# A change to a kernel

A Trainium2 kernel in raw Bass. Each change is traced through the code before it is run; then its result is given, and at the end why.

## The inputs

From the reference program:

~~~python
kernel_name = 'mk_metaformer_d1_conv_nhwc256_r2_977fab'
~~~

The reference program's inputs, by name, type and shape:

~~~text
x: float32 [4, 32, 32, 128]
L0_conv_w_offset: float32 [3, 3, 128, 27]
L0_conv_b_offset: float32 [27]
L0_conv_filt: float32 [128, 128, 3, 3]
L0_ffn_gate_w: float32 [128, 8]
L0_ffn_gate_b: float32 [8]
L0_ffn_W1: float32 [8, 128, 256]
L0_ffn_b1: float32 [8, 256]
L0_ffn_W2: float32 [8, 256, 128]
L0_ffn_b2: float32 [8, 128]
~~~

## The kernel

This version passes the check below. Parts that the changes do not touch are left out, as marked.

~~~python
from contextlib import ExitStack
import concourse.bass as bass
from concourse import mybir
F32 = mybir.dt.float32
BF16 = mybir.dt.bfloat16
I32 = mybir.dt.int32
U32 = mybir.dt.uint32
ALU = mybir.AluOpType
ACT = mybir.ActivationFunctionType
AX_X = mybir.AxisListType.X
P = 128
IMAGES, SIDE = 4, 32
C = 128
TAPS = 9
OFFS = 3 * TAPS
TILE = 4
TILES = SIDE // TILE
BANDS = IMAGES * SIDE // TILE
BPI = BANDS // IMAGES
REACH = 2
HALO = REACH + 1
WIN = TILE + 2 * HALO
Q = WIN * WIN
PADDED = SIDE + 2 * HALO
# ... lines 25 to 33 left out
TT = TILE * TILE
UNITS = [4, 4, 1]
GROUPS = [2, 3, 3]
EXPERTS, HID = 8, 256
HALVES = HID // P
BLOCK = 256
SUBS = BLOCK // P
IDLE = P * BANDS + BLOCK
REGION_BITS = 13
REGION = 1 << REGION_BITS
# ... lines 44 to 49 stand in the diff
RING = 4
SP_PADS = EXPERTS // 2
GB = 4
BACK = 4
T_RANK, T_REGION, T_THRESH = 0, EXPERTS, 2 * EXPERTS
T_TRI = T_THRESH + P * BANDS // BLOCK
T_BLK = T_TRI + EXPERTS * EXPERTS
T_BLKROW = T_BLK + BLOCKS
T_COLS = T_BLKROW + BLOCKS
# ... lines 59 to 62 left out
SLOW_LINKS = 55
# ... lines 64 to 101 left out
def program(nc, x_rows, x_tiles, w_offset, b_offset, filt, gate_w, gate_b, experts,
            rel, fold, base, ident, before, table, dest, padding, out):
    with ExitStack() as ctx:
        def sb(name, shape, dt=F32):
            return ctx.enter_context(nc.sbuf_tensor(name, shape, dt))
        def sem(name):
            return ctx.enter_context(nc.semaphore(name))
# ... lines 109 to 114 left out
        ident_sb = sb("ident_sb", [P, P])
        before_f = sb("before_f", [P, P])
        before_sb = sb("before_sb", [P, P], BF16)
        every_sb = sb("every_sb", [P, P], BF16)
        table_sb = sb("table_sb", [P, T_COLS])
# ... lines 120 to 129 left out
        ones = sb("ones", [P, 1])
        warm = sb("warm", [P, 1])
# ... lines 132 to 151 left out
        S = sb("S", [Q, 2, TAPS * P])
# ... lines 153 to 178 left out
        both = sb("both", [P, 2, EXPERTS], BF16)
        seen = sb("seen", [P, 2, EXPERTS], BF16)
        place = sb("place", [P, EXPERTS])
        placed = sb("placed", [P, 2, EXPERTS])
        slot_f = sb("slot_f", [P, 2])
        slot = sb("slot", [P, 2, 2], U32)
        payload = sb("payload", [P, 2, 2, ROW])
        e_all = sb("e_all", [P, BANDS, EXPERTS])
        e_sum = sb("e_sum", [P, BANDS])
        share = sb("share", [P, 2, BANDS])
# ... lines 189 to 200 stand in the diff
        w_blk = sb("w_blk", [P, RING, WROW])
        rows_in = sb("rows_in", [P, RING, SUBS, ROW])
        to = sb("to", [P, RING, SUBS], I32)
        rowsT = sb("rowsT", [C, RING, BLOCK])
        hid = sb("hid", [P, RING, HALVES, BLOCK])
        y = sb("y", [P, RING, SUBS, C])
        y_back = wide[:, 0:BACK * 2 * GB * C].rearrange("p (r b c2 c) -> p r b c2 c", r=BACK, c2=2, b=GB)
        res = sb("res", [P, BACK, GB, C])
        bank = [ctx.enter_context(nc.psum_tensor(f"bank{n}", [P, 512], F32)) for n in range(8)]
        S_ = {}
        for name in (
# ... lines 212 to 214 left out
            "offs_ready mask_ready near_ready near_psum far_ready dve_stat8 dve_hat dve_stat dve_rstd dve_slow prod_ready "
            "dist_ready S_psum S_ready "
# ... lines 217 to 223 stand in the diff
            "stored_0 stored_1 stored_2 stored_3"
        ).split():
# ... lines 226 to 231 left out
        def band_loop(eng, step):
            for b in range(HEAD):
                step(b, b % 2, b // 2 + 1)
            with eng.Fori(0, STRIDES) as i:
                for place in range(STRIDE):
                    step(i * STRIDE + (HEAD + place), place % 2, i * 2 + ((HEAD + place) // 2 + 1))
            for b in range(TAIL, BANDS):
                step(b, b % 2, b // 2 + 1)
        def no_band(b):
            return isinstance(b, int) and not 0 <= b < BANDS
        def settle(eng):
            eng.sem_inc(s.settled, 1)
        def block_at(turn, place):
# ... lines 245 to 258 stand in the diff
            return isinstance(turn, int) and turn * RING + place == 0
        def is_last(turn, place):
            return isinstance(turn, int) and turn * RING + place == BLOCKS - 1
        rows_arrived = (s.rows_in_0, s.rows_in_1, s.rows_in_2, s.rows_in_3)
        w_arrived = (s.w_in_0, s.w_in_1, s.w_in_2, s.w_in_3)
# ... lines 264 to 267 left out
        def image_rows(m):
            return x_nat[:, m * BPI:(m + 1) * BPI, :]
# ... lines 270 to 276 stand in the diff
            eng.wait_ge(s.far_ready, 1)
            return eng.value_load(far[0:1, 0:1], min_val=0, max_val=1)
        def at_least(eng, semaphore, value):
            if not isinstance(value, int) or value > 0:
                eng.wait_ge(semaphore, value)
        @block.sync
        def _(sp):
# ... lines 284 to 294 left out
            def store_lines(m, first, n, stored):
                lo = HALO + m * PITCH + TILE * first
                sp.wait_ge(s.xn_ready, m * BPI + first + n)
                sp.dma_start(lines[lo:lo + TILE * n].rearrange("(b r) j c -> (r j) b c", r=TILE),
                             image_rows(m)[:, first:first + n, :]).then_inc(stored, 16)
# ... lines 300 to 313 left out
            def pad_image():
                flat = xpad.rearrange("m r w c -> (m r w c)")
                row, edge = PADDED * C, HALO * C
                rest = HALO * row - edge
                for m in range(IMAGES):
                    first = m * PADDED * row + HALO * row - edge
# ... lines 320 to 326 left out
                for m in range(IMAGES):
                    cells = xpad[m, HALO:HALO + SIDE, HALO:HALO + SIDE, :].rearrange("(b r) (t d) c -> r d t b c",
                                                                                     r=TILE, d=TILE)
                    for r in range(TILE):
                        for d in range(TILE):
                            first = SIDE * r + TILES * d
# ... lines 333 to 348 left out
            sp.dma_start(routed[IDLE_ROW:IDLE_ROW + BLOCK, :].rearrange("(j p) w -> p j w", p=P),
                         padding_sb[:, :, :].bitcast(F32)).then_inc(s.idle_written, 16)
# ... lines 351 to 354 left out
            with sp.If(flag):
                pad_image()
                with sp.Fori(0, BANDS) as b:
                    sp.wait_ge(s.base_free, b + 1)
                    sp.dma_start(base_sb[:, :], base[b]).then_inc(s.base_loaded, 16)
            with sp.Else():
                for b in range(2, BPI):
                    load_windows(b, b % 2, 0, TILE * b)
# ... lines 363 to 371 stand in the diff
                    min_val=0, max_val=IDLE_ROW)
                return rows
            def load_weights(turn, place, row):
                i, slot, uses = block_at(turn, place)
                expert = nc.s_assert_within(row >> REGION_BITS, 0, EXPERTS - 1)
                at_least(sp, s.y_done, i - (RING - 1))
                sp.dma_start(w_blk[:, slot, :], w_all[:, expert, :]).then_inc(w_arrived[slot], 16)
            def load_rows(turn, place, row):
                i, slot, uses = block_at(turn, place)
                at_least(sp, s.rowsT_psum, i - (RING - 1))
# ... lines 382 to 409 stand in the diff
            back = result[0:2 * P * BANDS, :].rearrange("(p g n) d -> p g (n d)", p=P, n=2 * GB)
            out_v = out.rearrange("p (g b) c -> p g (b c)", b=GB)
# ... lines 412 to 420 left out
            for slot in range(BACK):
                sp.wait_ge(stored[slot], 16 * (BANDS // GB // BACK))
        @block.gpsimd
        def _(pool):
# ... lines 425 to 427 left out
            nc.gpsimd.memset(ones[:, :], 1.0).then_inc(s.zeroed, 1)
            nc.gpsimd.memset(xnT[:, :, :, :], 0.0).then_inc(s.zeroed, 1)
            nc.gpsimd.memset(eps_t[:, :], LN_T_EPS).then_inc(s.zeroed, 1)
            nc.gpsimd.memset(every_sb[:, :], 1.0).then_inc(s.zeroed, 1)
            nc.gpsimd.memset(seen[:, 0, :], 0.0).then_inc(s.zeroed, 1)
# ... lines 433 to 514 left out
        def _(act):
# ... lines 516 to 526 left out
            def std_image(m):
                act.wait_ge(s.stats8, m * BPI + BPI)
                bands = slice(m * BPI, (m + 1) * BPI)
# ... lines 530 to 546 left out
            def mask_image(m):
                act.wait_ge(s.offs_ready, m + 1)
                bands = slice(m * BPI, (m + 1) * BPI)
# ... lines 550 to 574 left out
            def evacuate_samples(b, par, g):
                at_least(act, s.e_psum, b - 1)
                act.wait_ge(s.samp_psum, b * 3 + g + 1)
                nc.scalar.activation(
                    sample_view(par, g),
                    bank[5 + (par + g) % 2][:, 0:GROUPS[g] * TAPS * TT].rearrange(
                        "c (t k p) -> c t k p", k=TAPS, p=TT), ACT.Copy).then_inc(s.samp_act, 1)
            def std_band(b, par):
                act.wait_ge(s.mean1_ready, b + 1)
                nc.scalar.activation(sd1[:, par:par + 1], mv1[:, par, 1:2], ACT.Sqrt,
                                     bias=eps_t[:, :]).then_inc(s.std1_ready, 1)
# ... lines 586 to 591 stand in the diff
                mask_image(m)
            act.wait_ge(s.warmed, 1)
            nc.scalar.activation(warm[:, :], ones[:, :], ACT.Sqrt).then_inc(s.warmed, 1)
            flag = is_far(act)
            with act.If(flag):
                with act.Fori(0, BANDS // 2) as i:
                    for par in range(2):
                        b = i * 2 + par
                        for k in range(TAPS):
                            act.wait_ge(s.g_psum, b * TAPS + k + 1)
                            nc.scalar.activation(samp[:, par, k, :], bank[k % 2][:, 0:P], ACT.Copy
# ... lines 603 to 608 stand in the diff
                    more = not known or b + 1 < BANDS
# ... lines 610 to 613 left out
                    if not known or b >= 2:
                        evacuate_tokens(b - 2, par)
                    evacuate_samples(b, par, 0)
                    if not known or b >= 1:
                        std_band(b - 1, 1 - par)
                    evacuate_samples(b, par, 1)
# ... lines 620 to 652 stand in the diff
                for j in range(GB):
                    second = y_back[:, g % BACK, j, 1, :]
                    nc.scalar.activation(second, second, ACT.Copy, scale=share[:, 1, g * GB + j:g * GB + j + 1]
                                         ).then_inc(s.scaled, 1)
        @block.vector
        def _(dve):
            def stats_image(m):
                bands = range(m * BPI, (m + 1) * BPI)
                for b in bands:
# ... lines 662 to 665 left out
                    last = nc.vector.bn_stats(st8[:, b, :], x_nat[:, b, :])
                last.then_inc(s.dve_stat8, 1)
# ... lines 668 to 670 left out
            def normalise_image(m):
                bands = range(m * BPI, (m + 1) * BPI)
                dve.wait_ge(s.std8, m + 1)
                nc.vector.reciprocal(rs8[:, bands[0]:bands[-1] + 1], sd8[:, bands[0]:bands[-1] + 1]).then_inc(s.rstd8, 1)
                dve.wait_ge(s.rstd8, m + 1)
                for b in bands:
                    nc.vector.tensor_scalar(x_nat[:, b, :], x_nat[:, b, :], mv8[:, b, 0:1],
                                            rs8[:, b:b + 1], ALU.subtract, ALU.mult).then_inc(s.xn_ready, 1)
            def offsets_image(m):
                dve.wait_ge(s.fold_psum, m * 2 + 2)
                bands = slice(m * BPI, (m + 1) * BPI)
# ... lines 682 to 745 left out
            def choose(b, par, link):
# ... lines 747 to 767 left out
                elif link == 4:
                    nc.vector.tensor_tensor(both[:, par, :], chosen[:, par, 0, :], chosen[:, par, 1, :], ALU.add
                                            ).then_inc(s.route, 1)
                else:
                    at_least(dve, s.place_psum, b)
                    nc.vector.tensor_tensor(seen[:, 1 - par, :], seen[:, par, :], both[:, par, :], ALU.add
                                            ).then_inc(s.route, 1)
            def place_rows(b, par, link):
                if no_band(b):
                    return
                if link == 0:
                    dve.wait_ge(s.place_psum, b + 1)
                    nc.vector.tensor_tensor(place[:, :], bank[3][:, 0:EXPERTS],
                                            table_sb[:, T_REGION:T_REGION + EXPERTS], ALU.add).then_inc(s.place_ready, 1)
                elif link == 1:
                    dve.wait_ge(s.place_ready, b + 1)
# ... lines 784 to 786 left out
                elif link == 2:
                    dve.wait_ge(s.placed_ready, b + 1)
                    at_least(dve, s.slot_ready, b)
                    nc.vector.tensor_reduce(slot_f[:, :], placed[:, :, :], AX_X, ALU.add).then_inc(s.slot_f_ready, 1)
                else:
                    dve.wait_ge(s.slot_f_ready, b + 1)
                    if not isinstance(b, int) or b >= 2:
                        dve.wait_ge((s.scat_even, s.scat_odd)[par],
                                    (b // 2) * 32 if isinstance(b, int) else (b - par) * 16)
                    nc.vector.tensor_copy(slot[:, par, :], slot_f[:, :]).then_inc(s.slot_ready, 1)
# ... lines 797 to 802 stand in the diff
            dve.wait_ge(s.early_loaded, 16 * N_EARLY)
# ... lines 804 to 807 left out
            for b in range(2):
                for link in range(4):
# ... lines 810 to 819 left out
            with dve.If(flag):
                def gathered_band(b, par):
                    n = [0]
                    def link(ins, total=SLOW_LINKS):
# ... lines 824 to 865 left out
                    gathered_band(b, b)
# ... lines 867 to 873 stand in the diff
                    place_rows(b - 3, other, 0)
                    hats(b + 2, par, 1)
                    place_rows(b - 3, other, 1)
                    hats(b + 2, par, 2)
# ... lines 878 to 883 stand in the diff
                    choose(b - 2, par, 1)
# ... lines 885 to 890 left out
                band_loop(dve, step)
# ... lines 892 to 896 left out
                normalise(b, 1)
# ... lines 898 to 945 stand in the diff
                if not isinstance(i, int):
                    settle(dve)
                at_least(dve, sent[slot], uses * (16 * SUBS))
                if not isinstance(i, int):
                    settle(dve)
                nc.vector.tensor_copy(to[:, slot, :].unsqueeze(2), rows_in[:, slot, :, C:C + 1].bitcast(I32)
                                      ).then_inc(s.to_ready, 1)
            def finish(turn, place):
                i, slot, uses = block_at(turn, place)
                dve.wait_ge(s.y_psum2, i + 1)
                at_least(dve, sent[slot], uses * (16 * SUBS))
                b2_row = w_blk[:, slot, WROW - C:].unsqueeze(1).broadcast_to([P, SUBS, C])
                nc.vector.tensor_tensor(y[:, slot, :, :], bank[slot][:, BLOCK:2 * BLOCK].rearrange(
                    "p (j c) -> p j c", c=C), b2_row, ALU.add).then_inc(s.y_done, 1)
            def block_step(turn, place):
                finish(turn, place)
                if not is_last(turn, place):
# ... lines 963 to 968 stand in the diff
                dve.wait_ge(back_arrived[group_slot], 16 * (uses + 1))
                at_least(dve, stored[group_slot], 16 * uses)
                for j in range(GB):
                    b = g * GB + j
                    nc.vector.scalar_tensor_tensor(res[:, group_slot, j, :], y_back[:, group_slot, j, 0, :], share[:, 0, b:b + 1],
                                                   x1[:, b, :], ALU.mult, ALU.add).then_inc(s.res_step, 1)
# ... lines 975 to 979 left out
        def _(pe):
            pe.wait_ge(s.early_loaded, 16 * N_EARLY)
            pe.wait_ge(s.zeroed, N_CLEARED)
            def transpose_image(m):
                at_least(pe, s.xnT_ready, m * 2)
                for b in range(BPI):
                    pe.wait_ge(s.xn_ready, m * BPI + b + 1)
                    last = nc.tensor.transpose(bank[b // 4][:, (b % 4) * P:(b % 4 + 1) * P],
                                               x_nat[:, m * BPI + b, :], ident_sb[:, :])
                    if b % 4 == 3:
                        last.then_inc(s.xnT_psum, 1)
            def convolve(m, h):
                pe.wait_ge(s.xnT_ready, m * 2 + 2)
                at_least(pe, s.conv_ready, (m * 2 + h - 1) * 4)
                for k in range(TAPS):
                    g = (k + h) % 4
                    last = nc.tensor.matmul(
# ... lines 997 to 1000 left out
            def fold_groups(m, h):
# ... lines 1002 to 1004 left out
                for b in range(4):
                    c0 = (4 * h + b) * OFFS
                    last = nc.tensor.matmul(bank[5][:, c0:c0 + OFFS], conv_sb[:, h, b * P:(b + 1) * P], fold_sb[:, :],
                                            start=True, stop=True)
                last.then_inc(s.fold_psum, 1)
            def transpose_hats(b, par, u):
# ... lines 1011 to 1013 left out
                for i in range(UNITS[u]):
                    last = nc.tensor.transpose(
# ... lines 1016 to 1031 left out
            for m in range(IMAGES):
                last = nc.tensor.matmul(bank[6][0:1, 0:1], near_n[:, m:m + 1], ones[:, :],
                                        start=(m == 0), stop=(m == IMAGES - 1))
            last.then_inc(s.near_psum, 1)
            def sample(b, par, loads, g):
# ... lines 1037 to 1041 left out
                for i in range(GROUPS[g]):
                    t = sum(GROUPS[:g]) + i
                    last = nc.tensor.matmul(bank[5 + (par + g) % 2][:, i * TAPS * TT:(i + 1) * TAPS * TT],
                                            xwin[:, par, t, :], weights[:, t], start=True, stop=True)
                last.then_inc(s.samp_psum, 1)
            FIRST_TAPS = 5
            def project(b, par, taps):
                if taps[0] == 0:
                    at_least(pe, s.x1_ready, b)
                for j in taps:
                    last = nc.tensor.matmul(bank[7][:, 0:C], samp[:, par, j, :], filt_sb[:, j, :],
                                            start=(j == 0), stop=(j == TAPS - 1))
                if taps[-1] == TAPS - 1:
                    last.then_inc(s.e_psum, 1)
            def samples_ready(b):
                pe.wait_ge(s.samp_act, b * 3 + 3)
            def transpose_tokens(b, par):
                pe.wait_ge(s.xn2_ready, b + 1)
                nc.tensor.transpose(bank[4][:, 0:P], xn2[:, par, :], ident_sb[:, :]).then_inc(s.t_psum, 1)
            def gate(b, par):
# ... lines 1062 to 1073 stand in the diff
                pe.wait_ge(s.win_even, 16 * WINDOW_LOADS)
                pe.wait_ge(s.win_odd, 16 * WINDOW_LOADS)
                with pe.Fori(0, BANDS // 2) as i:
                    for par in range(2):
                        b = i * 2 + par
                        pe.wait_ge(s.gsum_ready, b + 1)
                        for k in range(TAPS):
                            if k >= 2:
                                pe.wait_ge(s.samp_slow, b * TAPS + k - 1)
                            nc.tensor.transpose(bank[k % 2][:, 0:P], gsum[:, k, :], ident_sb[:, :]
                                                ).then_inc(s.g_psum, 1)
                        pe.wait_ge(s.samp_slow, b * TAPS + TAPS)
                        for j in range(TAPS):
                            last = nc.tensor.matmul(bank[7][:, 0:C], samp[:, par, j, :], filt_sb[:, j, :],
                                                    start=(j == 0), stop=(j == TAPS - 1))
                        last.then_inc(s.e_psum, 1)
# ... lines 1090 to 1095 stand in the diff
                    more = not known or b + 1 < BANDS
                    if more:
                        transpose_hats(b + 1, 1 - par, 0)
                        transpose_hats(b + 1, 1 - par, 1)
# ... lines 1100 to 1105 stand in the diff
                        samples_ready(b - 1)
                        project(b - 1, 1 - par, range(FIRST_TAPS))
                    if not known or b >= 2:
                        transpose_tokens(b - 2, par)
                    if not known or b >= 1:
                        project(b - 1, 1 - par, range(FIRST_TAPS, TAPS))
                    if not known or b >= 2:
# ... lines 1113 to 1116 left out
                band_loop(pe, step)
# ... lines 1118 to 1120 left out
                pe.wait_ge(s.route, (b - 2) * 6 + 1)
                transpose_tokens(b - 1, 0)
# ... lines 1123 to 1172 stand in the diff
    import numpy as np
    import concourse.bacc as bacc
    from concourse.bass_utils import run_bass_kernel_spmd
    x = np.asarray(x)
    rows = x.reshape(BANDS, TILE, TILES, TILE, C).transpose(1, 3, 2, 0, 4).reshape(P, BANDS, C)
    tiles = x.reshape(BANDS, TILE, TILES, TILE, C).transpose(2, 1, 3, 0, 4).reshape(P, BANDS, C)
    w2 = np.asarray(L0_ffn_W2).reshape(EXPERTS, HALVES, P, C).transpose(2, 0, 1, 3)
# ... lines 1180 to 1205 left out
~~~

## The check

Each version is built for the chip and then run in the instruction-level simulator with its race detector on. The run must end, and the outputs must be finite and agree with the reference within bounds. A version can fail by a data race, a semaphore race, a deadlock, NaN or inf, wrong values, a read of memory that it has not written, or a refusal by the build. The simulator fills memory that was never written with NaN and refuses most reads of bytes that still belong to an earlier tile. The race detector takes semaphore waits and drains, with what follows from them, as order. Queue order serves between TensorE's matmuls and transposes, except in the row-tile case below; on another engine it does not order a compute instruction's write after an earlier compute instruction's read, whatever the distance. It also counts as data races, when nothing orders them, two engines on one PSUM bank and 32-partition quadrant, reads included; two matmuls from different row tiles of one tiling mode into one bank and quadrant; and two Pool instructions in which different Q7 cores both read or both write the same 16 partitions, the cores being counted from each operand's start partition. A wait on an engine's compute instruction covers its earlier compute instructions. Most reads of SBUF or PSUM bytes last written under another tensor's name are refused, padding included.

## Change 1, to the kernel above

~~~diff
--- before.py
+++ after.py
@@ -44,6 +44,10 @@
 IDLE_ROW = (EXPERTS - 1) * REGION + IDLE
 assert IDLE + BLOCK <= REGION
 BLOCKS = (2 * P * BANDS + EXPERTS * (BLOCK - 1)) // BLOCK
+EARLY_BANDS = 25
+EARLY = 16
+assert EARLY <= (EARLY_BANDS * 2 * P - EXPERTS * (BLOCK - 1)) // BLOCK + 1
+LATE = BLOCKS - EARLY
 ROW = C + 1
 W_UP = HID + HALVES
 WROW = W_UP + HALVES * C + C
@@ -189,12 +193,16 @@
         count = sb("count", [1, EXPERTS])
         over_t = sb("over_t", [1, EXPERTS, P * BANDS // BLOCK])
         nblk = sb("nblk", [1, EXPERTS])
+        full = sb("full", [1, EXPERTS])
+        capped = sb("capped", [1, EXPERTS + 1])
+        done = sb("done", [1, EXPERTS + 1])
+        jump = sb("jump", [1, EXPERTS])
+        step_e = sb("step_e", [1, EXPERTS])
+        start_row = sb("start_row", [1, LATE])
         tri_t = sb("tri_t", [1, EXPERTS, EXPERTS])
         upto = sb("upto", [1, EXPERTS])
         past = sb("past", [1, BLOCKS, EXPERTS])
         past_n = sb("past_n", [1, BLOCKS, EXPERTS])
-        blk_e = sb("blk_e", [1, BLOCKS])
-        blk_first = sb("blk_first", [1, BLOCKS])
         blk_row = sb("blk_row", [1, BLOCKS])
         blk_i = sb("blk_i", [1, BLOCKS], I32)
         pad_row = sb("pad_row", [1, EXPERTS], I32)
@@ -217,7 +225,7 @@
             "win_even win_odd samp_psum samp_act e_psum x1_ready std1_ready mean1_ready xn2_ready "
             "t_psum xn2T_ready l_psum base_free base_loaded idx_ready gathered gsum_ready g_psum samp_slow "
             "route stashed place_psum place_ready placed_ready slot_f_ready slot_ready payload_ready scat_even scat_odd "
-            "exp_in exp_out warmed share_step count_psum plan_step pad_ready plan_ready idle_written pads_written "
+            "exp_in exp_out warmed share_step count_psum early_psum early_step early_ready plan_step pad_ready plan_ready idle_written pads_written "
             "rows_in_0 rows_in_1 rows_in_2 rows_in_3 w_in_0 w_in_1 w_in_2 w_in_3 "
             "rowsT_psum rowsT_ready h_psum h_ready y_psum2 to_ready y_done "
             "sent_0 sent_1 sent_2 sent_3 back_0 back_1 back_2 back_3 scaled res_step res_ready "
@@ -245,14 +253,16 @@
             return turn * RING + place, place % RING, turn + place // RING
         TURNS = BLOCKS // RING
         REST = BLOCKS - TURNS * RING
-        def block_loop(eng, step):
-            for place in range(RING):
+        def block_loop(eng, step, first=0):
+            for place in range(first, RING):
                 step(0, place)
             with eng.Fori(1, TURNS) as turn:
                 for place in range(RING):
                     step(turn, place)
             for place in range(REST):
                 step(TURNS, place)
+        def hidden_bank(slot):
+            return bank[RING + (slot + 1) % RING]
         def previous(turn, place):
             return (turn - 1, RING - 1) if place == 0 else (turn, place - 1)
         def is_first(turn, place):
@@ -270,7 +280,7 @@
         def rows_of(ap, n):
             return ap.rearrange("(one o) -> one o", one=1).broadcast_to([P, n])
         def write_padding(eng, e):
-            row = eng.value_load(pad_row[0:1, e:e + 1], min_val=e * REGION, max_val=e * REGION + P * BANDS)
+            row = eng.value_load(pad_row[0:1, bass.ds(e, 1)], min_val=0, max_val=(EXPERTS - 1) * REGION + P * BANDS)
             eng.dma_start(routed[bass.ds(row, BLOCK), :].rearrange("(j p) w -> p j w", p=P),
                           padding_sb[:, :, :].bitcast(F32)).then_inc(s.pads_written, 16)
         def is_far(eng):
@@ -363,9 +373,6 @@
                 with sp.Fori(1, IMAGES) as m:
                     for r in range(BPI):
                         load_windows(m * BPI + r, r % 2, m, TILE * r)
-            sp.wait_ge(s.pad_ready, 1)
-            for e in range(SP_PADS):
-                write_padding(sp, e)
             def first_rows(turn, place, n):
                 _, rows = nc.values_load_multi_w_load_instructions(
                     blk_i[0:1, bass.ds(turn * RING + place, n)], engines=[mybir.EngineType.SP],
@@ -382,28 +389,41 @@
                 at_least(sp, s.to_ready, i - (RING - 1))
                 sp.dma_start(rows_in[:, slot, :, :], routed[bass.ds(row, BLOCK), :].rearrange("(j p) w -> p j w", p=P)
                              ).then_inc(rows_arrived[slot], 16)
-            def load_blocks(turn, places):
+            def load_blocks(turn, places, last_early=None, pad=None):
                 rows = list(first_rows(turn, places[0], 1))
                 for at, place in enumerate(places):
                     if at + 1 == len(rows) and not is_last(turn, place):
-                        rows += first_rows(turn, place + 1, min(2, len(places) - at))
+                        if place == last_early:
+                            everything_routed()
+                        rows += first_rows(turn, place + 1, 1 if place + 1 == last_early else min(2, len(places) - at))
                     load_weights(turn, place, rows[at])
                     if not is_last(turn, place):
                         load_rows(turn, place + 1, rows[at + 1])
+                    if pad is not None and place % 2 == 0:
+                        write_padding(sp, pad + place // 2)
+            def everything_routed():
+                sp.wait_ge(s.plan_ready, 1)
+                sp.wait_ge(s.idle_written, 16)
+                sp.wait_ge(s.scat_even, 32 * (BANDS // 2))
+                sp.wait_ge(s.scat_odd, 32 * (BANDS // 2))
+                sp.wait_ge(s.pads_written, 16 * EXPERTS)
             sp.wait_ge(s.experts_loaded, 16 * (EXPERTS // 2))
-            sp.wait_ge(s.plan_ready, 1)
+            sp.wait_ge(s.early_ready, 1)
             row, = first_rows(0, 0, 1)
             load_weights(0, 0, row)
-            sp.wait_ge(s.idle_written, 16)
-            sp.wait_ge(s.scat_even, 32 * (BANDS // 2))
-            sp.wait_ge(s.scat_odd, 32 * (BANDS // 2))
-            sp.wait_ge(s.pads_written, 16 * EXPERTS)
+            sp.wait_ge(s.scat_even, 32 * ((EARLY_BANDS + 1) // 2))
+            sp.wait_ge(s.scat_odd, 32 * (EARLY_BANDS // 2))
             load_rows(0, 0, row)
             load_rows(0, 1, *first_rows(0, 1, 1))
             load_blocks(0, range(1, RING))
-            assert TURNS % 2 == 1
-            with sp.Fori(0, TURNS // 2) as i:
-                load_blocks(i * 2 + 1, range(2 * RING))
+            assert EARLY == 4 * RING and SP_PADS == 4 and TURNS % 2 == 1 and TURNS > 4
+            sp.wait_ge(s.pad_ready, 1)
+            with sp.Fori(1, 3) as turn:
+                load_blocks(turn, range(RING), pad=(turn - 1) * 2)
+            load_blocks(3, range(RING), last_early=RING - 1)
+            with sp.Fori(2, TURNS // 2) as i:
+                load_blocks(i * 2, range(2 * RING))
+            load_blocks(TURNS - 1, range(RING))
             load_blocks(TURNS, range(REST))
             for slot in range(RING):
                 sp.wait_ge(sent[slot], 16 * SUBS * (TURNS + (slot < REST)))
@@ -586,6 +606,11 @@
             def evacuate_tokens(b, par):
                 act.wait_ge(s.t_psum, b + 1)
                 nc.scalar.activation(xn2T[:, par, :], bank[4][:, 0:P], ACT.Copy).then_inc(s.xn2T_ready, 1)
+            def evacuate_rows(turn, place):
+                i, slot, uses = block_at(turn, place)
+                act.wait_ge(s.rowsT_psum, i + 1)
+                at_least(act, s.h_psum, i - (RING - 1))
+                nc.scalar.activation(rowsT[:, slot, :], bank[slot][:, 0:BLOCK], ACT.Copy).then_inc(s.rowsT_ready, 1)
             for u in range(3):
                 evacuate_S(0, 0, u)
             for m in range(1, IMAGES):
@@ -603,6 +628,7 @@
                                                  ).then_inc(s.samp_slow, 1)
                         std_band(b, par)
                         evacuate_tokens(b, par)
+                evacuate_rows(0, 0)
             with act.Else():
                 def step(b, par, _):
                     known = isinstance(b, int)
@@ -620,33 +646,29 @@
                     evacuate_samples(b, par, 2)
                 band_loop(act, step)
                 evacuate_tokens(BANDS - 2, 0)
+                evacuate_rows(0, 0)
                 std_band(BANDS - 1, 1)
                 evacuate_tokens(BANDS - 1, 1)
-            act.wait_ge(s.pad_ready, 1)
-            for e in range(SP_PADS, EXPERTS):
-                write_padding(act, e)
-            def evacuate_rows(turn, place):
-                i, slot, uses = block_at(turn, place)
-                act.wait_ge(s.rowsT_psum, i + 1)
-                at_least(act, s.h_psum, i - (RING - 1))
-                nc.scalar.activation(rowsT[:, slot, :], bank[slot][:, 0:BLOCK], ACT.Copy).then_inc(s.rowsT_ready, 1)
             def gelu(turn, place):
                 i, slot, uses = block_at(turn, place)
                 act.wait_ge(s.h_psum, i + 1)
                 at_least(act, s.y_psum2, i - (RING - 1))
                 for h in range(HALVES):
-                    nc.scalar.activation(hid[:, slot, h, :], bank[RING + slot][:, h * BLOCK:(h + 1) * BLOCK], ACT.Gelu,
+                    nc.scalar.activation(hid[:, slot, h, :], hidden_bank(slot)[:, h * BLOCK:(h + 1) * BLOCK], ACT.Gelu,
                                          bias=w_blk[:, slot, HID + h:HID + h + 1]).then_inc(s.h_ready, 1)
             def block_step(turn, place):
                 if not is_last(turn, place):
                     evacuate_rows(turn, place + 1)
                 gelu(turn, place)
+                if isinstance(turn, int) and turn == 0 and place >= 2:
+                    act.wait_ge(s.pad_ready, 1)
+                    for e in range(SP_PADS + 2 * (place - 2), SP_PADS + 2 * (place - 1)):
+                        write_padding(act, e)
+            act.wait_ge(s.warmed, 2)
+            nc.scalar.activation(warm[:, :], ones[:, :], ACT.Gelu).then_inc(s.warmed, 1)
+            block_loop(act, block_step)
             act.wait_ge(s.exp_in, 1)
             nc.scalar.activation(e_all[:, :, :], e_all[:, :, :], ACT.Exp).then_inc(s.exp_out, 1)
-            act.wait_ge(s.warmed, 2)
-            nc.scalar.activation(warm[:, :], ones[:, :], ACT.Gelu).then_inc(s.warmed, 1)
-            evacuate_rows(0, 0)
-            block_loop(act, block_step)
             act.wait_ge(s.share_step, 3)
             for g in range(BANDS // GB):
                 act.wait_ge(back_arrived[g % BACK], 16 * (g // BACK + 1))
@@ -797,6 +819,73 @@
             def run(chain, b, par, links):
                 for link in links:
                     chain(b, par, link)
+            def row_of(first, n):
+                return table_sb[0:1, first:first + n]
+            n_thr = P * BANDS // BLOCK
+            def blocks_of(counted):
+                return nc.vector.tensor_tensor(
+                    over_t[:, :, :], counted[:, :].unsqueeze(2).broadcast_to([1, EXPERTS, n_thr]),
+                    row_of(T_THRESH, n_thr).unsqueeze(1).broadcast_to([1, EXPERTS, n_thr]), ALU.is_gt)
+            def triangle(blocks):
+                return nc.vector.tensor_tensor(
+                    tri_t[:, :, :], blocks[:, :].unsqueeze(1).broadcast_to([1, EXPERTS, EXPERTS]),
+                    row_of(T_TRI, EXPERTS * EXPERTS).rearrange("o (a b) -> o a b", a=EXPERTS), ALU.mult)
+            def passed(ends, n):
+                return nc.vector.tensor_tensor(
+                    past[:, 0:n, :], row_of(T_BLK, n).unsqueeze(2).broadcast_to([1, n, EXPERTS]),
+                    ends.unsqueeze(1).broadcast_to([1, n, EXPERTS]), ALU.is_ge)
+            def stepped(n):
+                return nc.vector.tensor_tensor(
+                    past_n[:, 0:n, :], past[:, 0:n, :],
+                    step_e[:, :].unsqueeze(1).broadcast_to([1, n, EXPERTS]), ALU.mult)
+            EARLY_LINKS = 15
+            def plan_early(link):
+                if link == 0:
+                    dve.wait_ge(s.early_psum, 1)
+                    nc.vector.memset(capped[:, 0:1], 0.0).then_inc(s.early_step, 1)
+                    nc.vector.memset(done[:, EXPERTS:EXPERTS + 1], 0.0).then_inc(s.early_step, 1)
+                    nc.vector.tensor_scalar(count[:, :], bank[3][0:1, 2 * EXPERTS:3 * EXPERTS], 1.0 - BLOCK, None, ALU.add
+                                            ).then_inc(s.early_step, 1)
+                    return
+                dve.wait_ge(s.early_step, link + 2)
+                if link == 1:
+                    blocks_of(count).then_inc(s.early_step, 1)
+                elif link == 2:
+                    nc.vector.tensor_reduce(full[:, :], over_t[:, :, :], AX_X, ALU.add).then_inc(s.early_step, 1)
+                elif link == 3:
+                    triangle(full).then_inc(s.early_step, 1)
+                elif link == 4:
+                    nc.vector.tensor_reduce(upto[:, :], tri_t[:, :, :], AX_X, ALU.add).then_inc(s.early_step, 1)
+                elif link == 5:
+                    passed(upto[:, :], EARLY).then_inc(s.early_step, 1)
+                elif link == 6:
+                    nc.vector.tensor_scalar(step_e[:, :], full[:, :], -float(BLOCK), float(REGION), ALU.mult, ALU.add
+                                            ).then_inc(s.early_step, 1)
+                elif link == 7:
+                    stepped(EARLY).then_inc(s.early_step, 1)
+                elif link == 8:
+                    nc.vector.tensor_reduce(blk_row[:, 0:EARLY], past_n[:, 0:EARLY, :], AX_X, ALU.add
+                                            ).then_inc(s.early_step, 1)
+                elif link == 9:
+                    nc.vector.tensor_tensor(blk_i[:, 0:EARLY], blk_row[:, 0:EARLY], row_of(T_BLKROW, EARLY), ALU.add
+                                            ).then_inc(s.early_ready, 1)
+                    nc.vector.tensor_scalar(capped[:, 1:1 + EXPERTS], upto[:, :], float(EARLY), None, ALU.min
+                                            ).then_inc(s.early_step, 1)
+                elif link == 10:
+                    nc.vector.tensor_tensor(done[:, 0:EXPERTS], capped[:, 1:1 + EXPERTS], capped[:, 0:EXPERTS], ALU.subtract
+                                            ).then_inc(s.early_step, 1)
+                elif link == 11:
+                    nc.vector.tensor_tensor(jump[:, :], done[:, 1:1 + EXPERTS], done[:, 0:EXPERTS], ALU.subtract
+                                            ).then_inc(s.early_step, 1)
+                elif link == 12:
+                    nc.vector.tensor_scalar(jump[:, :], jump[:, :], float(BLOCK), float(REGION), ALU.mult, ALU.add
+                                            ).then_inc(s.early_step, 1)
+                elif link == 13:
+                    nc.vector.tensor_scalar(start_row[:, :], row_of(T_BLK, LATE), done[0:1, 0:1], None, ALU.add
+                                            ).then_inc(s.early_step, 1)
+                else:
+                    nc.vector.tensor_scalar(start_row[:, :], start_row[:, :], float(BLOCK), None, ALU.mult
+                                            ).then_inc(s.early_step, 1)
             for m in range(IMAGES):
                 stats_image(m)
                 normalise_image(m)
@@ -867,7 +956,10 @@
                 with dve.Fori(1, BANDS // 2) as i:
                     gathered_band(i * 2, 0)
                     gathered_band(i * 2 + 1, 1)
+                for link in range(EARLY_LINKS):
+                    plan_early(link)
             with dve.Else():
+                PLANNED = {EARLY_BANDS + 3: range(0, 5), EARLY_BANDS + 4: range(5, 10)}
                 def step(b, par, _):
                     other = 1 - par
                     hats(b + 2, par, 0)
@@ -878,6 +970,9 @@
                     place_rows(b - 3, other, 2)
                     hats(b + 2, par, 3)
                     place_rows(b - 3, other, 3)
+                    if isinstance(b, int):
+                        for link in PLANNED.get(b, ()):
+                            plan_early(link)
                     residual(b - 1, other, 0)
                     choose(b - 2, par, 0)
                     residual(b - 1, other, 1)
@@ -898,48 +993,34 @@
                 run(place_rows, b - 1, 0, range(4))
                 run(choose, b, 1, range(CHAIN))
                 run(place_rows, b, 1, range(4))
+                for link in range(10, EARLY_LINKS):
+                    plan_early(link)
             m = [0]
             def then(ins):
                 ins.then_inc(s.plan_step, 1)
                 m[0] += 1
                 dve.wait_ge(s.plan_step, m[0])
-            def row_of(first, n):
-                return table_sb[0:1, first:first + n]
-            n_thr = P * BANDS // BLOCK
             dve.wait_ge(s.count_psum, 1)
-            then(nc.vector.tensor_copy(count[:, :], bank[6][0:1, 0:EXPERTS]))
+            dve.wait_ge(s.early_step, EARLY_LINKS + 2)
+            then(nc.vector.tensor_copy(count[:, :], bank[4][0:1, 0:EXPERTS]))
             nc.vector.tensor_tensor(pad_row[:, :], count[:, :], row_of(T_REGION, EXPERTS), ALU.add
                                     ).then_inc(s.pad_ready, 1)
-            then(nc.vector.tensor_tensor(over_t[:, :, :], count[:, :].unsqueeze(2).broadcast_to([1, EXPERTS, n_thr]),
-                                         row_of(T_THRESH, n_thr).unsqueeze(1).broadcast_to([1, EXPERTS, n_thr]),
-                                         ALU.is_gt))
+            then(blocks_of(count))
             then(nc.vector.tensor_reduce(nblk[:, :], over_t[:, :, :], AX_X, ALU.add))
-            then(nc.vector.tensor_tensor(tri_t[:, :, :], nblk[:, :].unsqueeze(1).broadcast_to([1, EXPERTS, EXPERTS]),
-                                         row_of(T_TRI, EXPERTS * EXPERTS).rearrange("o (a b) -> o a b", a=EXPERTS),
-                                         ALU.mult))
+            then(nc.vector.tensor_tensor(nblk[:, :], nblk[:, :], done[:, 0:EXPERTS], ALU.subtract))
+            then(triangle(nblk))
             then(nc.vector.tensor_reduce(upto[:, :], tri_t[:, :, :], AX_X, ALU.add))
-            then(nc.vector.tensor_tensor(past[:, :, :], row_of(T_BLK, BLOCKS).unsqueeze(2).broadcast_to([1, BLOCKS, EXPERTS]),
-                                         upto[:, :].unsqueeze(1).broadcast_to([1, BLOCKS, EXPERTS]), ALU.is_ge))
-            then(nc.vector.tensor_reduce(blk_e[:, :], past[:, :, :], AX_X, ALU.add))
-            then(nc.vector.tensor_tensor(past_n[:, :, :], past[:, :, :],
-                                         nblk[:, :].unsqueeze(1).broadcast_to([1, BLOCKS, EXPERTS]), ALU.mult))
-            then(nc.vector.tensor_reduce(blk_first[:, :], past_n[:, :, :], AX_X, ALU.add))
-            then(nc.vector.scalar_tensor_tensor(blk_row[:, :], blk_first[:, :], -float(BLOCK), row_of(T_BLKROW, BLOCKS),
-                                                ALU.mult, ALU.add))
-            then(nc.vector.scalar_tensor_tensor(blk_row[:, :], blk_e[:, :], float(REGION), blk_row[:, :],
-                                                ALU.mult, ALU.add))
-            nc.vector.tensor_scalar(blk_i[:, :], blk_row[:, :], float(IDLE_ROW), None, ALU.min
+            then(passed(upto[:, :], LATE))
+            then(nc.vector.scalar_tensor_tensor(step_e[:, :], nblk[:, :], -float(BLOCK), jump[:, :], ALU.mult, ALU.add))
+            then(stepped(LATE))
+            then(nc.vector.tensor_reduce(blk_row[:, EARLY:], past_n[:, 0:LATE, :], AX_X, ALU.add))
+            then(nc.vector.tensor_tensor(blk_row[:, EARLY:], blk_row[:, EARLY:], start_row[:, :], ALU.add))
+            nc.vector.tensor_scalar(blk_i[:, EARLY:], blk_row[:, EARLY:], float(IDLE_ROW), None, ALU.min
                                     ).then_inc(s.plan_ready, 1)
             dve.wait_ge(s.stashed, BANDS)
             nc.vector.tensor_tensor(e_all[:, :, :], top_all[:, :, :],
                                     top_all[:, :, 0:1].broadcast_to([P, BANDS, EXPERTS]), ALU.subtract
                                     ).then_inc(s.exp_in, 1)
-            dve.wait_ge(s.exp_out, 1)
-            nc.vector.tensor_reduce(e_sum[:, :], e_all[:, :, :], AX_X, ALU.add).then_inc(s.share_step, 1)
-            dve.wait_ge(s.share_step, 1)
-            nc.vector.reciprocal(share[:, 0, :], e_sum[:, :]).then_inc(s.share_step, 1)
-            dve.wait_ge(s.share_step, 2)
-            nc.vector.tensor_tensor(share[:, 1, :], e_all[:, :, 1], share[:, 0, :], ALU.mult).then_inc(s.share_step, 1)
             def keep_dest(turn, place):
                 i, slot, uses = block_at(turn, place)
                 dve.wait_ge(rows_arrived[slot], uses * 16 + 16)
@@ -963,6 +1044,12 @@
                     keep_dest(turn, place + 1)
             keep_dest(0, 0)
             block_loop(dve, block_step)
+            dve.wait_ge(s.exp_out, 1)
+            nc.vector.tensor_reduce(e_sum[:, :], e_all[:, :, :], AX_X, ALU.add).then_inc(s.share_step, 1)
+            dve.wait_ge(s.share_step, 1)
+            nc.vector.reciprocal(share[:, 0, :], e_sum[:, :]).then_inc(s.share_step, 1)
+            dve.wait_ge(s.share_step, 2)
+            nc.vector.tensor_tensor(share[:, 1, :], e_all[:, :, 1], share[:, 0, :], ALU.mult).then_inc(s.share_step, 1)
             dve.wait_ge(s.share_step, 3)
             for g in range(BANDS // GB):
                 group_slot, uses = g % BACK, g // BACK
@@ -1062,12 +1149,55 @@
                 pe.wait_ge(s.xn2T_ready, b + 1)
                 nc.tensor.matmul(bank[4][:, 0:EXPERTS], xn2T[:, par, :], gw_sb[:, :],
                                  start=True, stop=True).then_inc(s.l_psum, 1)
+            def count_early(par):
+                nc.tensor.matmul(bank[3][:, 2 * EXPERTS:3 * EXPERTS], every_sb[:, :], seen[:, par, :], start=True, stop=True
+                                 ).then_inc(s.early_psum, 1)
+            def count_all():
+                pe.wait_ge(s.route, BANDS * 6)
+                nc.tensor.matmul(bank[4][:, 0:EXPERTS], every_sb[:, :], seen[:, 0, :], start=True, stop=True
+                                 ).then_inc(s.count_psum, 1)
             def count_places(b, par):
                 pe.wait_ge(s.route, b * 6 + 5)
                 where = bank[3][:, 0:EXPERTS]
                 nc.tensor.matmul(where, before_sb[:, :], both[:, par, :], start=True, stop=False)
                 nc.tensor.matmul(where, every_sb[:, :], seen[:, par, :], start=False, stop=True
                                  ).then_inc(s.place_psum, 1)
+            def transpose_rows(turn, place):
+                i, slot, uses = block_at(turn, place)
+                pe.wait_ge(rows_arrived[slot], uses * 16 + 16)
+                at_least(pe, s.y_done, i - (RING - 1))
+                if isinstance(i, int) and bank[slot] is bank[3]:
+                    pe.wait_ge(s.place_ready, BANDS)
+                for j in range(SUBS):
+                    last = nc.tensor.transpose(bank[slot][:, j * P:(j + 1) * P], rows_in[:, slot, j, 0:C], ident_sb[:, :])
+                last.then_inc(s.rowsT_psum, 1)
+            def up(turn, place):
+                i, slot, uses = block_at(turn, place)
+                pe.wait_ge(w_arrived[slot], uses * 16 + 16)
+                pe.wait_ge(s.rowsT_ready, i + 1)
+                at_least(pe, s.h_ready, (i - (RING - 1)) * HALVES)
+                if isinstance(i, int) and hidden_bank(slot) is bank[4]:
+                    pe.wait_ge(s.pad_ready, 1)
+                for h in range(HALVES):
+                    last = nc.tensor.matmul(hidden_bank(slot)[:, h * BLOCK:(h + 1) * BLOCK],
+                                            w_blk[:, slot, h * P:(h + 1) * P], rowsT[:, slot, :], start=True, stop=True)
+                last.then_inc(s.h_psum, 1)
+            def down(turn, place):
+                i, slot, uses = block_at(turn, place)
+                pe.wait_ge(s.h_ready, i * HALVES + HALVES)
+                for j in range(SUBS):
+                    for h in range(HALVES):
+                        last = nc.tensor.matmul(bank[slot][:, BLOCK + j * C:BLOCK + (j + 1) * C],
+                                                hid[:, slot, h, j * P:(j + 1) * P],
+                                                w_blk[:, slot, W_UP + h * C:W_UP + (h + 1) * C],
+                                                start=(h == 0), stop=(h == HALVES - 1))
+                last.then_inc(s.y_psum2, 1)
+            def block_step(turn, place):
+                up(turn, place)
+                if not is_last(turn, place):
+                    transpose_rows(turn, place + 1)
+                if not is_first(turn, place):
+                    down(*previous(turn, place))
             pe.wait_ge(s.consts_loaded, 16 * N_CONSTS)
             flag = is_far(pe)
             with pe.If(flag):
@@ -1090,6 +1220,13 @@
                         transpose_tokens(b, par)
                         gate(b, par)
                         count_places(b, par)
+                pe.wait_ge(s.route, BANDS * 6)
+                pe.wait_ge(s.place_ready, BANDS)
+                count_early(0)
+                count_all()
+                transpose_rows(0, 0)
+                block_step(0, 0)
+                block_step(0, 1)
             with pe.Else():
                 def step(b, par, loads):
                     known = isinstance(b, int)
@@ -1100,6 +1237,8 @@
                     if not known or b >= 3:
                         pe.wait_ge(s.x1_ready, b - 1)
                         count_places(b - 3, 1 - par)
+                    if known and b - 3 == EARLY_BANDS:
+                        count_early(1 - par)
                     if more:
                         transpose_hats(b + 1, 1 - par, 2)
                     if not known or b >= 1:
@@ -1123,50 +1262,18 @@
                 samples_ready(b)
                 project(b, 1, range(TAPS))
                 gate(b - 1, 0)
+                transpose_rows(0, 0)
                 pe.wait_ge(s.x1_ready, b + 1)
                 count_places(b - 1, 0)
                 pe.wait_ge(s.route, (b - 1) * 6 + 1)
                 transpose_tokens(b, 1)
+                block_step(0, 0)
                 gate(b, 1)
+                block_step(0, 1)
                 pe.wait_ge(s.place_ready, b)
                 count_places(b, 1)
-            pe.wait_ge(s.route, BANDS * 6)
-            nc.tensor.matmul(bank[6][:, 0:EXPERTS], every_sb[:, :], seen[:, 0, :], start=True, stop=True
-                             ).then_inc(s.count_psum, 1)
-            def transpose_rows(turn, place):
-                i, slot, uses = block_at(turn, place)
-                pe.wait_ge(rows_arrived[slot], uses * 16 + 16)
-                at_least(pe, s.y_done, i - (RING - 1))
-                for j in range(SUBS):
-                    last = nc.tensor.transpose(bank[slot][:, j * P:(j + 1) * P], rows_in[:, slot, j, 0:C], ident_sb[:, :])
-                last.then_inc(s.rowsT_psum, 1)
-            def up(turn, place):
-                i, slot, uses = block_at(turn, place)
-                pe.wait_ge(w_arrived[slot], uses * 16 + 16)
-                pe.wait_ge(s.rowsT_ready, i + 1)
-                at_least(pe, s.h_ready, (i - (RING - 1)) * HALVES)
-                for h in range(HALVES):
-                    last = nc.tensor.matmul(bank[RING + slot][:, h * BLOCK:(h + 1) * BLOCK],
-                                            w_blk[:, slot, h * P:(h + 1) * P], rowsT[:, slot, :], start=True, stop=True)
-                last.then_inc(s.h_psum, 1)
-            def down(turn, place):
-                i, slot, uses = block_at(turn, place)
-                pe.wait_ge(s.h_ready, i * HALVES + HALVES)
-                for j in range(SUBS):
-                    for h in range(HALVES):
-                        last = nc.tensor.matmul(bank[slot][:, BLOCK + j * C:BLOCK + (j + 1) * C],
-                                                hid[:, slot, h, j * P:(j + 1) * P],
-                                                w_blk[:, slot, W_UP + h * C:W_UP + (h + 1) * C],
-                                                start=(h == 0), stop=(h == HALVES - 1))
-                last.then_inc(s.y_psum2, 1)
-            def block_step(turn, place):
-                up(turn, place)
-                if not is_last(turn, place):
-                    transpose_rows(turn, place + 1)
-                if not is_first(turn, place):
-                    down(*previous(turn, place))
-            transpose_rows(0, 0)
-            block_loop(pe, block_step)
+                count_all()
+            block_loop(pe, block_step, 2)
             down(TURNS, REST - 1)
 def kernel(x, L0_conv_w_offset, L0_conv_b_offset, L0_conv_filt, L0_ffn_gate_w, L0_ffn_gate_b,
            L0_ffn_W1, L0_ffn_b1, L0_ffn_W2, L0_ffn_b2):
~~~

### Trace

1. Inventory, in diff order.
   - Constants EARLY_BANDS=25, EARLY=16, LATE.
   - New [1,n] tensors full, capped, done, jump, step_e, start_row; blk_e and blk_first removed.
   - New semaphores early_psum, early_step, early_ready.
   - `block_loop` gets `first`; `hidden_bank(slot)` rotates banks 4..7.
   - `write_padding` takes a runtime e.
   - SP: the pads move into turns 1 and 2; `everything_routed` splits the early loads from the late ones.
   - ACT: `evacuate_rows` moves earlier; its pads go into block steps 2 and 3; Exp moves later.
   - DVE: `plan_early` runs at steps 28 and 29 and in the tail; the late plan is rewritten; the share chain moves later.
   - PE: `count_early` (bank 3), `count_all` (bank 4); blocks 0 and 1 start inside the band tail.

2. Constants. BANDS = 4·32/4 = 32. BLOCKS = (8192+2040)//256 = 39, TURNS = 9, REST = 3, LATE = 23. The assert needs 16 <= (6400−2040)//256+1 = 18, which holds. `TURNS % 2 == 1 and TURNS > 4` holds.

3. Does `count_early` run at all? It needs an integer b equal to 28. HEAD, STRIDE and TAIL are left out. The third argument `i * 2 + ...` implies a stride of 4, `count_places(b - 3)` needs HEAD >= 3, and HEAD is even. The look-ahead `hats(b + 2)` keeps runtime b at 29 or less. HEAD=4 and TAIL=28 fit, so steps 28 to 31 are unrolled. The exact values stay unseen.

4. Which counts does it read? At b=28, par=0, the call is `count_early(1)`, reading seen[:,1]. choose(24) wrote that at link 5 (route 150). `count_places(25, 1)` just before waits for route 155, so the content is bands 0..24. Is seen[:,1] overwritten too soon? choose(26) link 5 writes `seen[:, 1 - par, :]` with par 0, and waits for place_psum >= 26, which `count_places(25)` meets. DVE step 28 however runs `plan_early(0)` first, with `dve.wait_ge(s.early_psum, 1)`. That line orders the overwrite after the matmul.

5. PSUM bank 3 at the same step. PE issues, back to back:
   - count_places(25), writing bank[3][:, 0:8], ending in `.then_inc(s.place_psum, 1)` (value 26);
   - `if known and b - 3 == EARLY_BANDS: count_early(1 - par)`, writing `bank[3][:, 2 * EXPERTS:3 * EXPERTS]`, columns 16:24, all 128 partitions.

   DVE step 28 runs place_rows(25, other, 0): `dve.wait_ge(s.place_psum, b + 1)`, value 26, then a tensor_tensor whose input is `bank[3][:, 0:EXPERTS]`. Could any wait separate the two? The DVE wait covers count_places(25) and earlier PE work, but count_early comes after it. In the other direction, PE last waited for x1_ready >= 27 (met in DVE step 27) and route 155 (choose(25), step 27). Neither can include a DVE read that itself needs place_psum 26. count_early has no wait of its own, and early_psum is first waited for after all four place_rows links. So the PE write and the DVE read of bank 3 are unordered in all four quadrants. Disjoint columns do not help: the Trainium skill's PSUM page says that two engines on one bank and quadrant collide whichever bytes they touch.

6. Does the far branch differ? There `pe.wait_ge(s.place_ready, BANDS)` stands before `count_early(0)`, so the last bank 3 read is finished. The gap is in the near branch only. The neighbouring bank 3 writes are ordered. count_places(26) at PE step 29 waits for x1_ready 28, from residual(27) in DVE step 28, which follows both the place read and plan link 0's read. The final count_places(31) has `pe.wait_ge(s.place_ready, b)`.

7. early_step counts. Link 0 adds 3 and link 1 waits for 3; links 1..14 add one each, 17 in all, equal to EARLY_LINKS+2. capped[0] and done[8] are set in link 0 before links 10 and 11 read them. `full` counts k with count−255 > 256k if the omitted thresholds are the multiples of 256, which is a floor. Rows follow from the step REGION−256·full.

8. Scatter waits. SP needs scat_even 32·13 = 416 and scat_odd 384, bands 0..24. Could band 26 fill the even count early? Its slot write waits for (26//2)·32 = 416, so band 24 has landed first. Band 25 likewise waits for 384. No intermediate filling remains.

9. SP block order. load_blocks(3, range(4), last_early=3) fetches 12, then 13 and 14, then 15 alone. At place 3 it calls `everything_routed()` and then fetches 16. blk_i[16] is thus read only after plan_ready. Pads: SP writes e=0,1 in turn 1 and 2,3 in turn 2; ACT writes 4..7 at places 2 and 3. That totals 128 on pads_written.

10. Deadlock in the tail? PE block_step(0,0) needs rowsT_ready 1, which ACT gives after tokens(30). Its transpose of block 1 precedes gate(31), which needs tokens(31); ACT issues that next. up(0,1) needs rowsT_ready 2, from ACT's block step 0 after tokens(31). down(0,0) needs gelu(0,0). `transpose_rows(0,3)` waits for place_ready 32 after count_places(31) was issued. No cycle appears.

11. Other banks. Block 0 hidden uses bank 5 and block 1 bank 6, after samples_ready(31). Bank 7 comes at block 2, after x1_ready 32. Bank 4 comes at block 3, after `pe.wait_ge(s.pad_ready, 1)`, which follows DVE's count copy. count_all waits for route 192, past the logits read.

12. Weighing. The plan arithmetic and the semaphore counts hold. The fault is step 5: whenever the near branch runs, band step 28 leaves count_early's write to bank 3 unordered with place_rows(25)'s read. It needs no particular data and is met before any early block is loaded. The remaining doubts are whether the checked inputs take the near branch and the unseen HEAD and TAIL. The forecast is a data race by PSUM bank conflict.

Verdict before the run: it fails with a data race (chance of passing: 14 in 100).

### Result

The version failed with a data race.

~~~text
PsumBankConflict: PSUM bank conflict (core 0): DVE READ(bank3) and the earlier PE WRITE(bank3) both use PSUM bank 3, partitions 0-31, and nothing orders them: the earlier instruction is PE instruction #981 and engine DVE is only synchronized with PE instructions through #980.
Prior Instruction I-6065 :  PE Matmult out=[dt.float32@bank3_set+16:[[512, 128], [1, 8]]] in=[dt.bfloat16@seen_set+8:[[16, 128], [1, 8]], dt.bfloat16@every_sb_set:[[128, 128], [1, 128]]] start_tensor_calc=True stop_tensor_calc=True tile_size=(128, 128) tile_position=(0, 0)  update:S[early_psum]++1
Current Instruction I-4758 : DVE TensorTensor wait:S[place_psum]>=26 out=[dt.float32@place_set:[[8, 128], [1, 8]]] in=[dt.float32@bank3_set:[[512, 128], [1, 8]], dt.float32@table_sb_set+8:[[174, 128], [1, 8]]] op=AluOpType.add  update:S[place_ready]++1
~~~

## Trying a fix

Step 5 found it. PE instruction #981 is the `count_early` matmul, `bank3_set+16`; the DVE TensorTensor waiting for `place_psum` >= 26 is `place_rows(25)` link 0, synchronized with PE only through #980, `count_places(25)`. PE needs `place_ready` 26 before `count_early`, in the near branch only.

~~~diff
--- before.py
+++ after.py
@@ -1239,4 +1239,5 @@
                         count_places(b - 3, 1 - par)
                     if known and b - 3 == EARLY_BANDS:
+                        pe.wait_ge(s.place_ready, EARLY_BANDS + 1)
                         count_early(1 - par)
                     if more:
~~~

`place_rows(25)` link 0 raises `place_ready` to 26 when its bank 3 read ends, so `count_early` then follows it; link 27 of that count needs `count_places(26)`, which PE issues later. The new risk is a deadlock: before link 0, DVE step 28 runs only `hats(30, par, 0)`, whose waits are left out but likely concern work of earlier steps. A hidden fault in the moved block or padding code remains the larger doubt. Chance of passing: 77 in 100.

The patched version passed the check.

The run confirms that the wait orders the two accesses and that no deadlock follows with the checked inputs; it was not run on a chip. The forecast guessed at the left-out waits of `hats`. The patch cures the fault. It gives up an overlap: PE's later work in step 28 queues behind DVE's read. The matmul and its wait could also stand after `transpose_hats(b + 1, 1 - par, 2)`, which was not run.

## Why change 1 failed

The deciding rule is in the check: two engines on one PSUM bank and 32-partition quadrant are a data race when nothing orders them, reads included; the Trainium skill's PSUM page says that two engines that access one bank and quadrant at the same time collide, even on disjoint columns. Before the change, the only bank 3 writes printed in the near branch's band steps were those of `count_places`; the output of `transpose_hats` is left out. The increment of `count_places` released the DVE read, and the `x1_ready` wait in front of the next `count_places` placed that write after the read.

A chip can be harmed: the PSUM page reports `PSUM_COLLISION`, status 1004, and wrong data for readers that overlap a TensorE write. Whether these two short accesses overlap in time was not run.

The trace in hindsight. The trace's forecast was right, and step 5 decided it. The recounts hold: `x1_ready` 27, route 150 and 155, `early_step` 17, `scat_even` 416, `scat_odd` 384, `pads_written` 128. Step 3 rested on left-out HEAD and TAIL. The message settles that step 28 was unrolled and that the checker's run met the near branch, since the matmul reads `seen_set+8` and the wait is 26; the exact HEAD and TAIL stay unseen. Step 7's floor reading rested on unseen thresholds. The patched version's pass agrees with step 10, which saw no deadlock in the tail, for the checked inputs.

To carry over. When a matmul is added to a PSUM bank that another engine reads, find what orders it against each access by that engine to the same bank and quadrant. Disjoint columns do not separate them. If the new matmul is issued after the one whose increment releases the reader, the reader's wait does not cover it.
